# A change to a kernel

A Trainium2 kernel in raw Bass. Each change is traced through the code before it is run; then its result is given, and at the end why.

## The inputs

From the reference program:

~~~python
kernel_name = 'mk_early_fusion_embed_d1_tok_img512_r4_3cd7f2'
~~~

The reference program's inputs, by name, type and shape:

~~~text
x: float32 [8, 3, 224, 224]
x_txt: int32 [8, 512]
L0_tok_w: float32 [128, 768]
L0_tok_b: float32 [128]
L0_txt_w: float32 [50257, 128]
L0_attn_Wqkv: float32 [128, 384]
L0_attn_Wpos: float32 [128, 128]
L0_attn_u_bias: float32 [8, 16]
L0_attn_v_bias: float32 [8, 16]
L0_attn_Wproj: float32 [128, 128]
L0_attn_bproj: float32 [128]
L0_ffn_fc1_w: float32 [512, 128]
L0_ffn_fc1_b: float32 [512]
L0_ffn_fc2_w: float32 [64, 512]
L0_ffn_fc2_b: float32 [64]
~~~

## The kernel

This version passes the check below. Parts that the changes do not touch are left out, as marked.

~~~python
from contextlib import ExitStack
import concourse.bass as bass
from concourse import mybir
F32 = mybir.dt.float32
BF16 = mybir.dt.bfloat16
I32 = mybir.dt.int32
ALU = mybir.AluOpType
ACT = mybir.ActivationFunctionType
AXIS_X = mybir.AxisListType.X
BATCH = 8
CH = 128
HEADS = 8
DH = CH // HEADS
IMG = 196
TXT = 512
SEQ = IMG + TXT
TILES = 6
TP = SEQ // TILES
HALF = SEQ // 2
KP = 6
HID = 512
LOW = CH // 2
EPS = 1e-5
SCALE = DH**-0.5
GROUP = 4
ROWS = 120
STEPS = 6
SLOTS = 6
Q_PARTS = (0, 0, 0, 1, 1, 2)
K_PARTS = (0, 1, 2, 0, 1, 0)
PACKED = SLOTS * DH
EXTRA = 3
VW = 32
UNITS = HEADS // GROUP
def rows_of(t):
    return min(ROWS, SEQ - t * ROWS)
class Tally:
    def __init__(self, sem, per, before=0):
        self.sem, self.per, self.before, self.n = sem, per, before, 0
    def start(self, it):
        self.base, self.n = it * self.per + self.before, 0
    def inc(self, instruction):
        instruction.then_inc(self.sem, 1)
        self.n += 1
        return self.base + self.n
    def close(self):
        assert self.n == self.per, (self.n, self.per)
def alone(eng):
    eng.nop(nofuse=True)
def tiles3(ap, width):
    return ap[:, :, 0:3 * width].rearrange("p a (b c) -> p a b c", b=3)
def spread(ap, n):
    return ap.unsqueeze(2).broadcast_to([ap.shape[0], ap.shape[1], n])
def spread_to(ap, shape, axis):
    return ap.unsqueeze(axis).broadcast_to(shape)
SIDE = {"emb": 1, "emb_turn": 2, "norm_turn": 2, "proj": 4, "v": 2, "heads": 3, "back": 2, "out": 2,
        "low": 1, "fc1": 4, "fc2": 1}
HALF_TILES = TILES // 2
CHUNKS = HID // 128
LOWS = TILES // 2
SPLITS = (0, 1)
SPLIT_Q, SPLIT_K = SPLITS
SLOTS_U = STEPS * GROUP
SLOTS_B = UNITS * SLOTS_U
HALF_Q = STEPS // 2 * ROWS
STEPS_B = UNITS * STEPS
THIRD = 2 * GROUP
THIRDS_U = SLOTS_U // THIRD
THIRDS_B = UNITS * THIRDS_U
LEAD = 20
LAG = 2
PV_FROM = 2
COLS = 2 * ROWS
PAIR = 2
RAW_RING = 4
PAIRS_B = SLOTS_B // PAIR
SHIFT_RING = 3
EARLY_EMB, EARLY_TURN, EARLY_SQUARE = 4, 6, 14
FIN_STEPS = 8
PRESETS = RAW_RING + 2 * UNITS
AT_PROJ = (4, 5, 27, 29)
AT_HEADS = (9, 10, 11)
AT_BACK = (13, 14)
AT_OUT = (16, 17)
AT_LOW = 26
AT_FC1 = (28, 30, 32, 33)
AT_EMB = (34, 35)
AT_EMB_TURN = (36, 37)
AT_FC2 = (38, 39, 40, 41, 42, 43)
AT_V = (44, 45)
AT_NORM_TURN = (46, 47)
AT_FIRST = (6, 29)
AT_REST = (7, 30)
AT_SECOND = (8, 31)
AT_LAST = (9, 32)
AT_FIN_MEAN, AT_FIN_SQUARE, AT_FIN_VAR, AT_FIN_LOW = 18, 20, 22, 25
AT_GELU = 34
AT_MEAN, AT_SQUARE, AT_VAR = 38, 40, 42
def count(b, per, n):
    value = b * per + n
    return None if isinstance(value, int) and value <= 0 else value
def exists(b, n=0, per=1):
    return not isinstance(b, int) or 0 <= b * per + n < BATCH * per
def layer(nc, io, out):
    dram = {name: nc.dram_tensor("scratch_" + name, shape, dt, kind="Internal").ap() for name, shape, dt in (
        ("raw", (UNITS, GROUP, SEQ * (SEQ + 1)), F32),
    )}
    with ExitStack() as ctx:
        def sb(name, shape, dt=F32):
            return ctx.enter_context(nc.sbuf_tensor("s_" + name, shape, dt))
        def psum(name, shape, dt=F32):
            return ctx.enter_context(nc.psum_tensor(name, shape, dt))
        def sem(name):
            return ctx.enter_context(nc.semaphore(name))
# ... lines 115 to 175 left out
        ps_key = psum("ps_key", [128, 2, 512])
# ... lines 177 to 181 left out
        def three(width, bank=None):
            bank = ps_side[:] if bank is None else bank
            return bank[:, 0:3 * width].rearrange("p (b c) -> p b c", b=3)
# ... lines 185 to 194 left out
        pos_scored = sem("pos_scored")
        pos_read = sem("pos_read")
        key_scored = sem("key_scored")
        summed = sem("summed")
# ... lines 199 to 221 left out
        def reached(job, b, i=0):
            return count(b, SIDE[job], i + 1)
        block = ctx.enter_context(nc.Block())
        @block.sync
        def _(sp):
            def load_pack(dst, src, parts_of, g, at, arrived):
                for s, part in enumerate(parts_of):
                    sp.dma_start(dst[s * DH:(s + 1) * DH, :, at], src[g * GROUP * DH:(g + 1) * GROUP * DH, part, at]
                                 ).then_inc(arrived, 16)
            def load_q(b, g, half):
                used_by = SLOTS_U * (g - UNITS) + SLOTS_U // 2 * (half + 1)
                if (used := count(b, SLOTS_B, used_by)) is not None:
                    sp.wait_ge(key_scored, used)
                    alone(sp)
                sp.wait_ge(third_part, count(b, 2, 2))
                alone(sp)
                at = slice(0, HALF_Q) if half == 0 else slice(HALF_Q, SEQ)
                load_pack(q_pack[g], parts[SPLIT_Q], Q_PARTS, g, at, q_in[g][half])
            def load_k(b, g):
                if (used := count(b, SLOTS_B, SLOTS_U * (g - 1))) is not None:
                    sp.wait_ge(key_scored, used)
                    alone(sp)
                sp.wait_ge(third_part, count(b, 2, 3))
                alone(sp)
                load_pack(k_pack[g], parts[SPLIT_K], K_PARTS, g, slice(0, SEQ), k_in[g])
            def load_shifted(b, k):
                g, t = k // STEPS % UNITS, k % STEPS
                if (used := count(b, SLOTS_B, GROUP * (k - SHIFT_RING + 1))) is not None:
                    sp.wait_ge(turned, used)
                alone(sp)
                last = 2 * (k + (1 if t < STEPS - 1 else 0)) + 1
                for w in range(last - RAW_RING + 1, last + 1):
                    sp.wait_ge(raw_stored[w % RAW_RING], count(b, 16 * PAIRS_B // RAW_RING, 16 * (w // RAW_RING + 1)))
                    alone(sp)
                rows = dram["raw"][g, :, SEQ:SEQ * (SEQ + 1)].rearrange("h (n m) -> n h m", m=SEQ)
                sp.dma_start(shifted[k % SHIFT_RING][0:rows_of(t)], rows[t * ROWS:t * ROWS + rows_of(t)]
                             ).then_inc(shifted_in[k % SHIFT_RING], 16)
# ... lines 259 to 281 left out
            def batch(b):
                for k in range(STEPS_B):
                    if exists(b, (k + SHIFT_RING - 1) // STEPS, UNITS):
                        load_shifted(b, k + SHIFT_RING - 1)
                    if k == 0 and not (isinstance(b, int) and b == 0):
                        load_q(b, 1, 1)
                    if k == 1:
                        load_k(b, 1)
                    if k == 3 and exists(b + 1):
                        load_q(b + 1, 0, 0)
                    if k == 6 and exists(b + 1):
                        load_q(b + 1, 0, 1)
                    if k == 9 and exists(b + 1):
                        load_q(b + 1, 1, 0)
                        load_k(b + 1, 0)
# ... lines 297 to 302 left out
        def _(pool):
# ... lines 304 to 322 left out
            def keep_h(b):
                pool.wait_ge(emptied["emb_turn"], reached("emb_turn", b, 1))
                if (used := count(b, 1, 0)) is not None:
                    pool.wait_ge(h_moved, used)
                alone(pool)
                pool.tensor_copy(h_next[:], h[:]).then_inc(h_kept, 1)
            def move_h(b):
                pool.wait_ge(h_kept, count(b, 1, 1))
                if (used := count(b, 1, 0)) is not None:
                    pool.wait_ge(biased, used)
                alone(pool)
                pool.tensor_copy(h_now[:], h_next[:]).then_inc(h_moved, 1)
            def inverse_root(b, src, ready, dst, done):
                pool.wait_ge(ready, count(b, 1, 1))
                pool.tensor_tensor(dst[:], src[:], minus_half[:], ALU.pow).then_inc(done, 1)
            def spread_v(b, g):
                pool.wait_ge(emptied["v"], reached("v", b, 1))
                if (used := count(b, THIRDS_B, THIRDS_U * (g - 1))) is not None:
                    pool.wait_ge(weighed, used)
                alone(pool)
                pool.tensor_copy(v_ones[g][:, :, :, 0:DH],
                                 v_rows[:, :, g * GROUP * DH:(g + 1) * GROUP * DH]
                                 .rearrange("p j (h d) -> p j h d", h=GROUP)).then_inc(v_spread, 1)
            def add_bias(b):
                pool.wait_ge(h_moved, count(b, 1, 1))
                pool.tensor_tensor(fin_h[:], h_now[:], spread_to(b_proj[:], [TP, TILES, CH], 1),
                                   ALU.add).then_inc(biased, 1)
            def store_result(b):
                pool.wait_ge(result_ok, count(b, 1, 1))
                alone(pool)
                pool.dma_start(out[b].rearrange("(p j) c -> p j c", j=TILES), fin_h[:]
                               ).then_inc(result_stored, 16)
                pool.wait_ge(result_stored, count(b, 16, 16))
            def center(b):
                pool.wait_ge(mean_step, count(b, 2, 2))
                if (used := count(b, 1, -2)) is not None:
                    pool.wait_ge(low_ok, used)
                    pool.wait_ge(both_ok, used)
                pool.tensor_tensor(normed, h[:], spread(mean[:], CH), ALU.subtract).then_inc(centered_ok, 1)
            def normalize(b):
                inverse_root(b, var, var_ok, rstd, rstd_ok)
                pool.wait_ge(rstd_ok, count(b, 1, 1))
                pool.tensor_tensor(normed, normed, spread(rstd[:], CH), ALU.mult).then_inc(normed_ok, 1)
            def fin_center(b):
                pool.wait_ge(fin_step, count(b, FIN_STEPS, 5))
                pool.tensor_tensor(heads, fin_h[:], spread(fin_mean[:], CH), ALU.subtract
                                   ).then_inc(fin_centered, 1)
            def fin_normalize(b):
                inverse_root(b, fin_var, fin_var_ok, fin_rstd, fin_rstd_ok)
                pool.wait_ge(fin_rstd_ok, count(b, 1, 1))
                pool.tensor_tensor(normed, heads, spread(fin_rstd[:], CH), ALU.mult).then_inc(fin_normed, 1)
                pool.wait_ge(fin_normed, count(b, 1, 1))
                pool.tensor_tensor(fin_h[:], fin_h[:], normed, ALU.add).then_inc(both_ok, 1)
# ... lines 376 to 387 left out
            center(1)
            normalize(1)
            pool.wait_ge(finish_consts_in, 16 * 7)
            def batch(b):
                before, next_, after = exists(b - 1), exists(b + 1), exists(b + 2)
                if before:
                    add_bias(b - 1)
                move_h(b)
                if next_:
                    keep_h(b + 1)
                if after:
                    gather(b + 2)
                spread_v(b, 1)
                if before:
                    fin_center(b - 1)
                    fin_normalize(b - 1)
                if after:
                    center(b + 2)
                    normalize(b + 2)
                if before:
                    store_result(b - 1)
                if next_:
                    spread_v(b + 1, 0)
            batch(0)
            with pool.Fori(1, BATCH - 2) as b:
                batch(b)
            batch(BATCH - 2)
            batch(BATCH - 1)
            add_bias(BATCH - 1)
            fin_center(BATCH - 1)
            fin_normalize(BATCH - 1)
            store_result(BATCH - 1)
        @block.tensor
        def _(pe):
            side = {"emptied": None}
            def fill(job, b, i=0, bank=None):
                if bank is not None:
                    return bank
                if side["emptied"] is not None:
                    pe.wait_ge(*side["emptied"])
                side["emptied"] = (emptied[job], reached(job, b, i))
                return ps_side[:]
            def embed(b, half):
                if half == 0:
                    fill("emb", b)
                    pe.wait_ge(patches_in, count(b, 16, 16))
                for c in range(half * KP // 2, (half + 1) * KP // 2):
                    last = pe.matmul(ps_side[:, 0:IMG], tok_w[:, c, :], patches[:, c, :],
                                     start=(c == 0), stop=(c == KP - 1))
                if half == 1:
                    last.then_inc(filled["emb"], 1)
            def turn_embedding(b, a):
                fill("emb_turn", b, a)
                pe.wait_ge(emptied["emb"], reached("emb", b))
                alone(pe)
                for i in range(3):
                    j = 3 * a + i
                    n = (IMG - j + TILES - 1) // TILES
                    last = pe.transpose(three(CH)[0:n, i, :], emb_t[:, j:IMG:TILES], ident[:])
                last.then_inc(filled["emb_turn"], 1)
            def turn_normed(b, a):
                fill("norm_turn", b, a)
                pe.wait_ge(normed_ok, count(b, 1, 1))
                for i in range(3):
                    last = pe.transpose(three(TP)[:, i, :], normed[:, 3 * a + i, :], ident[0:TP, 0:TP])
                last.then_inc(filled["norm_turn"], 1)
            def project(b, i):
                fill("proj", b, i)
                pe.wait_ge(emptied["norm_turn"], reached("norm_turn", b, 1))
                m, a = i // 2, i % 2
                pe.matmul(ps_side[:, 0:HALF], w_qkv[:, m * CH:(m + 1) * CH],
                          normed_t[:, a * HALF:(a + 1) * HALF], start=True, stop=True).then_inc(filled["proj"], 1)
            def project_v(b, a):
                fill("v", b, a)
                pe.wait_ge(emptied["norm_turn"], reached("norm_turn", b, 1))
                for i in range(3):
                    last = pe.matmul(three(CH)[0:TP, i, :], normed_t[:, 3 * a + i:SEQ:TILES],
                                     w_qkv[:, 2 * CH:3 * CH], start=True, stop=True)
                last.then_inc(filled["v"], 1)
            def turn_heads(b, c, bank=None):
                bank = fill("heads", b, c, bank)
                pe.wait_ge(out_read, count(b, THIRDS_B, THIRDS_B))
                for i in range(2):
                    for g in range(UNITS):
                        at = (i * UNITS + g) * 128
                        last = pe.transpose(bank[0:TP, at:at + 128], out_t[g][:, 2 * c + i:SEQ:TILES], ident[:])
                last.then_inc(filled["heads"], 1)
            def turn_back(b, a, bank=None):
                bank = fill("back", b, a, bank)
                pe.wait_ge(emptied["heads"], reached("heads", b, 2))
                for i in range(3):
                    last = pe.transpose(three(TP, bank)[:, i, :], heads[:, 3 * a + i, :], ident[0:TP, 0:TP])
                last.then_inc(filled["back"], 1)
            def project_out(b, a, bank=None):
                bank = fill("out", b, a, bank)
                pe.wait_ge(emptied["back"], reached("back", b, 1))
                for i in range(3):
                    last = pe.matmul(three(CH, bank)[0:TP, i, :], heads_n[:, 3 * a + i, :], w_proj[:],
                                     start=True, stop=True)
                last.then_inc(filled["out"], 1)
            def turn_low(b, bank=None):
                bank = fill("low", b, 0, bank)
                pe.wait_ge(low_ok, count(b, 1, 1))
                alone(pe)
                for s in range(LOWS):
                    last = pe.transpose(bank[0:LOW, s * TP:(s + 1) * TP], low[:, s, :], ident[0:TP, 0:TP])
                last.then_inc(filled["low"], 1)
            def widen(b, c, bank=None):
                bank = fill("fc1", b, c, bank)
                pe.wait_ge(emptied["low"], reached("low", b))
                pe.matmul(bank[:, 0:LOWS * TP], w_up[:, c * 128:(c + 1) * 128], low_t[:],
                          start=True, stop=True).then_inc(filled["fc1"], 1)
            def narrow(b, i):
                s, half = i // 2, i % 2
                if i == 0:
                    fill("fc2", b)
                    pe.wait_ge(activated, count(b, 1, 1))
                for c in range(half * CHUNKS // 2, (half + 1) * CHUNKS // 2):
                    last = pe.matmul(ps_side[0:TP, s * LOW:(s + 1) * LOW], hidden[:, c, s * TP:(s + 1) * TP],
                                     fc2_t[:, c, :], start=(c == 0), stop=(c == CHUNKS - 1))
                if i == 2 * LOWS - 1:
                    last.then_inc(filled["fc2"], 1)
            def score_positions(b, n, bank=ps_pos, before=0):
                g, t, hh = n // SLOTS_U % UNITS, n // GROUP % STEPS, n % GROUP
                if t in (0, STEPS // 2) and hh == 0:
                    pe.wait_ge(q_in[g][t // (STEPS // 2)], count(b, 16 * SLOTS, 16 * SLOTS * (n // SLOTS_B + 1)))
                if (used := count(b, SLOTS_B, n - before)) is not None:
                    pe.wait_ge(pos_read, used)
                rows = rows_of(t)
                for a in range(2):
                    last = pe.matmul(bank[0:rows, a, 0:HALF], q_pack[g][:, hh, t * ROWS:t * ROWS + rows],
                                     pos_pack[:, g * GROUP + hh, a * HALF:(a + 1) * HALF], start=True, stop=True)
                last.then_inc(pos_scored, 1)
            def score_keys(b, n):
                g, t, hh = n // SLOTS_U, n // GROUP % STEPS, n % GROUP
                if t == 0 and hh == 0:
                    pe.wait_ge(k_in[g], count(b, 16 * SLOTS, 16 * SLOTS))
                if (used := count(b, SLOTS_B, n)) is not None:
                    pe.wait_ge(summed, used)
                rows = rows_of(t)
                for a in range(2):
                    last = pe.matmul(ps_key[0:rows, a, 0:HALF], q_pack[g][0:PACKED, hh, t * ROWS:t * ROWS + rows],
                                     k_pack[g][:, hh, a * HALF:(a + 1) * HALF], start=True, stop=True)
                last.then_inc(key_scored, 1)
            def turn(b, n):
                t, hh = n // GROUP % STEPS, n % GROUP
                rows = rows_of(t)
                pe.wait_ge(lowered, count(b, SLOTS_B, n + 1))
                if (used := count(b, SLOTS_B, n)) is not None:
                    pe.wait_ge(expd, used)
                for j in range(TILES):
                    last = pe.transpose(tiles3(ps_turn, ROWS)[0:TP, j // 3, j % 3, 0:rows],
                                        shifted[n // GROUP % SHIFT_RING][0:rows, hh, j:SEQ:TILES],
                                        ident[0:rows, 0:rows])
                last.then_inc(turned, 1)
            def weigh(b, m, j):
                u = m // THIRDS_U
                cols_ = rows_of(m * 2 % STEPS) + rows_of(m * 2 % STEPS + 1)
                if j == 0:
                    pe.wait_ge(expd, count(b, SLOTS_B, THIRD * (m + 1)))
                    if (used := count(b, THIRDS_B, m)) is not None:
                        pe.wait_ge(out_read, used)
                    pe.wait_ge(v_spread, count(b, UNITS, u + 1))
                for hh in range(GROUP):
                    last = pe.matmul(ps_out[hh * VW:(hh + 1) * VW, 0:cols_], v_ones[u % UNITS][:, j, hh, :],
                                     probs_t[m % 2][0:TP, hh, j, 0:cols_], start=(j == 0), stop=(j == TILES - 1))
                if j == TILES - 1:
                    last.then_inc(weighed, 1)
            def tail(b, n):
                if exists(b, n - LAG, SLOTS_B):
                    turn(b, n - LAG)
                j = n % THIRD - PV_FROM
                if 0 <= j < TILES and exists(b, n - THIRD, SLOTS_B):
                    weigh(b, n // THIRD - 1, j)
            def side_jobs(b, n):
                before, next_, after = exists(b - 1), exists(b + 1), exists(b + 2)
                if next_ and n in AT_PROJ:
                    project(b + 1, AT_PROJ.index(n))
                if before and n in AT_HEADS:
                    turn_heads(b - 1, AT_HEADS.index(n))
                if before and n in AT_BACK:
                    turn_back(b - 1, AT_BACK.index(n))
                if before and n in AT_OUT:
                    project_out(b - 1, AT_OUT.index(n))
                if after and n in AT_EMB:
                    embed(b + 2, AT_EMB.index(n))
                if after and n in AT_EMB_TURN:
                    turn_embedding(b + 2, AT_EMB_TURN.index(n))
                if before and n == AT_LOW:
                    turn_low(b - 1)
                if before and n in AT_FC1:
                    widen(b - 1, AT_FC1.index(n))
                if before and n in AT_FC2:
                    narrow(b - 1, AT_FC2.index(n))
                if next_ and n in AT_V:
                    project_v(b + 1, AT_V.index(n))
                if after and n in AT_NORM_TURN:
                    turn_normed(b + 2, AT_NORM_TURN.index(n))
            def batch(b):
                for n in range(SLOTS_B):
                    if exists(b, n + LEAD, SLOTS_B):
                        score_positions(b, n + LEAD)
                    score_keys(b, n)
                    tail(b, n)
                    side_jobs(b, n)
            pe.wait_ge(consts_in, 16 * 3)
            for half in range(2):
                embed(0, half)
            pe.wait_ge(more_consts_in, 16 * 5)
            for a in range(2):
                last = pe.matmul(ps_pos[:, a, 0:HALF], w_pos, pe_t[:, a * HALF:(a + 1) * HALF],
                                 start=True, stop=True)
            last.then_inc(pos_projected, 1)
            for a in range(2):
                turn_embedding(0, a)
            pe.wait_ge(no_bias, 1)
            pe.wait_ge(first_part, 1)
            for a in range(2):
                last = pe.matmul(ps_turn[0:HEADS, a, 0:HALF], v_less_u, rest[:, a * HALF:(a + 1) * HALF],
                                 start=True, stop=True)
            last.then_inc(bias_made, 1)
            pe.wait_ge(finish_consts_in, 16 * 7)
            pe.matmul(ps_key[0:LOW, 0, :], interp_t, fc1_t, start=True, stop=True).then_inc(up_done, 1)
            for a in range(2):
                turn_normed(0, a)
            for i in range(4):
                project(0, i)
            for a in range(2):
                project_v(0, a)
            pe.wait_ge(pos_in, 16 * (UNITS * SLOTS + EXTRA))
            pe.wait_ge(presets, PRESETS)
            pe.wait_ge(up_ok, 1)
            for n in range(LEAD):
                score_positions(0, n, (ps_pos, ps_key)[n % 2], before=1)
                if n in (EARLY_EMB, EARLY_EMB + 1):
                    embed(1, n - EARLY_EMB)
                if n in (EARLY_TURN, EARLY_TURN + 1):
                    turn_embedding(1, n - EARLY_TURN)
                if n >= LEAD - 2:
                    turn_normed(1, n - LEAD + 2)
            batch(0)
            with pe.Fori(1, BATCH - 2) as b:
                side["emptied"] = (emptied["norm_turn"], reached("norm_turn", b + 1, 1))
                batch(b)
            side["emptied"] = (emptied["norm_turn"], reached("norm_turn", BATCH - 1, 1))
            batch(BATCH - 2)
            batch(BATCH - 1)
            last_b = BATCH - 1
            for n in range(SLOTS_B, SLOTS_B + THIRD):
                tail(last_b, n)
            pe.wait_ge(summed, BATCH * SLOTS_B)
            for c in range(3):
                turn_heads(last_b, c, free[c])
            for a in range(2):
                turn_back(last_b, a, free[(3, 0)[a]])
            for a in range(2):
                project_out(last_b, a, free[1 + a])
            turn_low(last_b, free[3])
            for c in range(CHUNKS):
                widen(last_b, c, free[c])
            for c in range(CHUNKS):
                pe.wait_ge(activated, last_b + c + 1)
                for s in range(LOWS):
                    last = pe.matmul(free_fc2[s][0:TP, 0:LOW], hidden[:, c, s * TP:(s + 1) * TP],
                                     fc2_t[:, c, :], start=(c == 0), stop=(c == CHUNKS - 1))
            last.then_inc(filled["fc2"], 1)
        @block.scalar
        def _(act):
            def bias_embedding(b):
                act.wait_ge(filled["emb"], reached("emb", b))
                if (used := reached("emb_turn", b - 1, 1)) is not None:
                    act.wait_ge(filled["emb_turn"], used)
                act.activation(emb_t[:], ps_side[:, 0:IMG], ACT.Identity,
                               bias=cols[:, 0:1]).then_inc(emptied["emb"], 1)
            def square(b):
                act.wait_ge(centered_ok, count(b, 1, 1))
                act.activation(squares, normed, ACT.Square).then_inc(squared, 1)
            def take_normed(b, a):
                act.wait_ge(filled["norm_turn"], reached("norm_turn", b, a))
                if (used := count(b, 4, 0)) is not None:
                    act.wait_ge(filled["proj"], used)
                if (used := count(b, 2, 0)) is not None:
                    act.wait_ge(filled["v"], used)
                act.activation(normed_t[:].rearrange("c (p a b) -> c a b p", a=2, b=3)[:, a], three(TP),
                               ACT.Copy).then_inc(emptied["norm_turn"], 1)
            def take_projection(b, i):
                act.wait_ge(filled["proj"], reached("proj", b, i))
                if i == 0:
                    act.wait_ge(filled["norm_turn"], reached("norm_turn", b, 1))
                if i == 2:
                    if (used := count(b, 1, -1)) is not None:
                        act.wait_ge(fin_normed, used)
                m, a = i // 2, i % 2
                act.activation((q_x, k_x)[m][:, a * HALF:(a + 1) * HALF], ps_side[:, 0:HALF],
                               ACT.Copy).then_inc(emptied["proj"], 1)
            def first(b, t):
                if (used := count(b, 16 * SLOTS, 0)) is not None:
                    for packed in (q_in[0] + q_in[1], k_in)[t]:
                        act.wait_ge(packed, used)
                elif t == SPLIT_K:
                    act.wait_ge(pos_in, 16 * (UNITS * SLOTS + EXTRA))
                act.wait_ge(emptied["proj"], reached("proj", b, (1, 3)[t]))
                act.activation(parts[t][:, 0, :], (q_x, k_x)[t], ACT.Identity, bias=(cols[:, 1:2], 0.0)[t]
                               ).then_inc(first_part, 1)
            def second(b, t):
                act.wait_ge(rest_ok, count(b, 2, 1 + t + 1))
                act.activation(parts[t][:, 1, :], rest, ACT.Copy).then_inc(second_part, 1)
            def take_v(b, a):
                act.wait_ge(filled["v"], reached("v", b, a))
                if (used := count(b, UNITS, 0)) is not None:
                    act.wait_ge(v_spread, used)
                act.activation(v_rows[:, 3 * a:3 * a + 3, :], three(CH)[0:TP], ACT.Copy
                               ).then_inc(emptied["v"], 1)
            def take_back(b, a, bank=None):
                act.wait_ge(filled["back"], reached("back", b, a))
                act.activation(heads_n[:, 3 * a:3 * a + 3, :], three(TP, bank), ACT.Copy
                               ).then_inc(emptied["back"], 1)
            def fin_square(b):
                act.wait_ge(fin_centered, count(b, 1, 1))
                if exists(b + 2):
                    act.wait_ge(rest_ok, count(b, 2, 1 + 5))
                act.activation(normed, heads, ACT.Square).then_inc(fin_squared, 1)
            def take_low(b, bank=ps_side):
                act.wait_ge(filled["low"], reached("low", b))
                act.activation(low_t[:], bank[0:LOW, 0:LOWS * TP], ACT.Copy).then_inc(emptied["low"], 1)
            def gelu(b):
                act.wait_ge(emptied["fc1"], reached("fc1", b, 3))
                act.activation(hidden[:], hidden[:], ACT.Gelu).then_inc(activated, 1)
            def read_positions(b, n, bank=ps_pos):
                w, t, hh = n // PAIR, n // GROUP % STEPS, n % PAIR
                if hh == 0:
                    if (used := count(b, 16 * PAIRS_B // RAW_RING, 16 * (w // RAW_RING))) is not None:
                        act.wait_ge(raw_stored[w % RAW_RING], used)
                act.wait_ge(pos_scored, count(b, SLOTS_B, n + 1))
                rows = rows_of(t)
                act.activation(raw[w % RAW_RING][0:rows, hh, 1:SEQ + 1].rearrange("p (a n) -> p a n", a=2),
                               bank[0:rows, :, 0:HALF], ACT.Copy).then_inc(pos_read, 1)
            def store_raw(b, w):
                g, t, half = w // (2 * STEPS) % UNITS, w // 2 % STEPS, w % 2
                rows = dram["raw"][g].rearrange("h (n w) -> n h w", w=SEQ + 1)[t * ROWS:t * ROWS + rows_of(t)]
                act.wait_ge(pos_read, count(b, SLOTS_B, PAIR * (w + 1)))
                alone(act)
                act.dma_start(rows[:, PAIR * half:PAIR * (half + 1)], raw[w % RAW_RING][0:rows_of(t)]
                              ).then_inc(raw_stored[w % RAW_RING], 16)
            def exponentials(b, n):
                m, t, hh = n // THIRD, n // GROUP % STEPS, n % GROUP
                rows = rows_of(t)
                act.wait_ge(turned, count(b, SLOTS_B, n + 1))
                if n % THIRD == 0:
                    if (used := count(b, THIRDS_B, m - 1)) is not None:
                        act.wait_ge(weighed, used)
                at = t % 2 * ROWS
                act.activation(probs_t[m % 2][0:TP, hh, :, at:at + rows].rearrange("p (a b) n -> p a b n", a=2),
                               tiles3(ps_turn, ROWS)[0:TP, :, :, 0:rows], ACT.Exp, scale=SCALE).then_inc(expd, 1)
            def read_out(b, m):
                g, k = m // THIRDS_U % UNITS, m * 2 % STEPS
                cols_ = rows_of(k) + rows_of(k + 1)
                act.wait_ge(weighed, count(b, THIRDS_B, m + 1))
                if k == 0:
                    if (used := count(b, 3, 3 * (m // THIRDS_B))) is not None:
                        act.wait_ge(filled["heads"], used)
                act.activation(out_t[g][:, k * ROWS:k * ROWS + cols_], ps_out[:, 0:cols_],
                               ACT.Copy).then_inc(out_read, 1)
            def tail(b, n):
                if exists(b, n - LAG, SLOTS_B):
                    exponentials(b, n - LAG)
                if n % THIRD == 0 and exists(b, n - 2 * THIRD, SLOTS_B):
                    read_out(b, n // THIRD - 2)
            def side_jobs(b, n):
                before, next_, after = exists(b - 1), exists(b + 1), exists(b + 2)
                if next_ and n in AT_PROJ:
                    take_projection(b + 1, AT_PROJ.index(n))
                if next_ and n in AT_FIRST:
                    first(b + 1, AT_FIRST.index(n))
                if next_ and n in AT_SECOND:
                    second(b + 1, AT_SECOND.index(n))
                if before and n in AT_BACK:
                    take_back(b - 1, AT_BACK.index(n))
                if next_ and n in AT_V:
                    take_v(b + 1, AT_V.index(n))
                if after and n == AT_EMB[-1]:
                    bias_embedding(b + 2)
                if before and n == AT_FIN_SQUARE:
                    fin_square(b - 1)
                if before and n == AT_LOW:
                    take_low(b - 1)
                if after and n == AT_SQUARE:
                    square(b + 2)
                if before and n == AT_GELU:
                    gelu(b - 1)
                if after and n in AT_NORM_TURN:
                    take_normed(b + 2, AT_NORM_TURN.index(n))
            def batch(b):
                for n in range(SLOTS_B):
                    if exists(b, n + LEAD, SLOTS_B):
                        read_positions(b, n + LEAD)
                    tail(b, n)
                    if n % PAIR == PAIR - 1 and exists(b, n + LEAD, SLOTS_B):
                        store_raw(b, (n + LEAD) // PAIR)
                    side_jobs(b, n)
            act.wait_ge(consts_in, 16 * 3)
            bias_embedding(0)
            act.wait_ge(pos_projected, 1)
            pos_x = rest.rearrange("c (a n) -> c a n", a=2)
            act.activation(parts[1][:, 0, :].rearrange("c (a n) -> c a n", a=2), ps_pos[:, :, 0:HALF],
                           ACT.Copy)
            act.activation(pos_x, ps_pos[:, :, 0:HALF], ACT.Copy).then_inc(first_part, 1)
            act.wait_ge(rest_ok, 1)
            act.activation(parts[1][:, 1, :], pos_rest, ACT.Copy).then_inc(second_part, 1)
            act.wait_ge(bias_made, 1)
            act.activation(bias_x.rearrange("c (a n) -> c a n", a=2), ps_turn[0:HEADS, :, 0:HALF], ACT.Copy)
            act.activation(bias_parts[:, 0, :].rearrange("c (a n) -> c a n", a=2), ps_turn[0:HEADS, :, 0:HALF],
                           ACT.Copy).then_inc(bias_parted, 1)
            square(0)
            act.wait_ge(up_done, 1)
            act.activation(w_up[:], ps_key[0:LOW, 0, :], ACT.Copy, scale=0.5).then_inc(up_ok, 1)
            for a in range(2):
                take_normed(0, a)
            for i in range(2):
                take_projection(0, i)
            first(0, SPLIT_Q)
            second(0, SPLIT_Q)
            for i in range(2, 4):
                take_projection(0, i)
            first(0, SPLIT_K)
            second(0, SPLIT_K)
            for a in range(2):
                take_v(0, a)
            act.wait_ge(presets, PRESETS)
            for n in range(LEAD):
                read_positions(0, n, (ps_pos, ps_key)[n % 2])
                if n % PAIR == PAIR - 1:
                    store_raw(0, n // PAIR)
                if n == EARLY_EMB + 1:
                    bias_embedding(1)
                if n == EARLY_SQUARE:
                    square(1)
                if n >= LEAD - 2:
                    take_normed(1, n - LEAD + 2)
            batch(0)
            with act.Fori(1, BATCH - 2) as b:
                batch(b)
            batch(BATCH - 2)
            batch(BATCH - 1)
            last_b = BATCH - 1
            for n in range(SLOTS_B, SLOTS_B + THIRD + 1):
                tail(last_b, n)
            for a in range(2):
                take_back(last_b, a, free[(3, 0)[a]])
            fin_square(last_b)
            take_low(last_b, free[3])
            for c in range(CHUNKS):
                act.wait_ge(filled["fc1"], reached("fc1", last_b, c))
                act.activation(hidden[:, c, :], free[c][:, 0:LOWS * TP], ACT.Gelu,
                               bias=fc1_b[:, c:c + 1]).then_inc(activated, 1)
        @block.vector
        def _(dve):
            means = Tally(mean_step, 2)
            fin = Tally(fin_step, FIN_STEPS)
            def place_embedding(b, a):
                dve.wait_ge(gathered, count(b, 16 * TILES, 16 * TILES))
                dve.wait_ge(filled["emb_turn"], reached("emb_turn", b, a))
                whole = IMG // TILES
                if a == 0:
                    last = dve.tensor_copy(h[0:whole + 1, 0:3, :], three(CH)[0:whole + 1])
                else:
                    dve.tensor_copy(h[0:whole, 3:6, :], three(CH)[0:whole])
                    rest_tiles = IMG % TILES - 3
                    last = dve.tensor_copy(h[whole:whole + 1, 3:3 + rest_tiles, :],
                                           three(CH)[whole:whole + 1, 0:rest_tiles])
                last.then_inc(emptied["emb_turn"], 1)
            def means_of(b):
                means.start(b)
                dve.wait_ge(emptied["emb_turn"], reached("emb_turn", b, 1))
                m = means.inc(dve.reduce_sum(total[:], h[:], AXIS_X))
                dve.wait_ge(mean_step, m)
                means.inc(dve.tensor_scalar(mean[:], total[:], 1.0 / CH, None, ALU.mult))
                means.close()
            def variance(b):
                dve.wait_ge(squared, count(b, 1, 1))
                dve.reduce_sum(total[:], squares, AXIS_X).then_inc(var_step, 1)
                dve.wait_ge(var_step, count(b, 1, 1))
                dve.tensor_scalar(var[:], total[:], 1.0 / CH, EPS, ALU.mult, ALU.add).then_inc(var_ok, 1)
            def take_rest(b, t):
                dve.wait_ge(first_part, count(b, 2, 1 + t + 1))
                dve.wait_ge(third_part, count(b, 2, 1 + t))
                if t == SPLIT_K:
                    ins = dve.tensor_tensor(rest, k_x, parts[t][:, 0, :], ALU.subtract)
                else:
                    ins = dve.scalar_tensor_tensor(out=rest, in0=q_x, scalar=cols[:, 1:2], in1=parts[t][:, 0, :],
                                                   op0=ALU.add, op1=ALU.subtract)
                ins.then_inc(rest_ok, 1)
            def third(b, t):
                dve.wait_ge(second_part, count(b, 2, 1 + t + 1))
                dve.tensor_tensor(parts[t][:, 2, :], rest, parts[t][:, 1, :], ALU.subtract
                                  ).then_inc(third_part, 1)
            def divide_heads(b, c, bank=ps_side):
                if c == 0:
                    fin.start(b)
                if c > 0:
                    dve.wait_ge(emptied["heads"], reached("heads", b, c - 1))
                dve.wait_ge(filled["heads"], reached("heads", b, c))
                src = bank[0:TP].rearrange("p (x w) -> p x w", w=VW)
                m = fin.inc(dve.reciprocal(inv[:], src[:, :, DH]))
                dve.wait_ge(fin_step, m)
                dve.tensor_tensor(heads[:, 2 * c:2 * c + 2, :].rearrange("p j (x d) -> p (j x) d", d=DH),
                                  src[:, :, 0:DH], spread(inv[:], DH), ALU.mult).then_inc(emptied["heads"], 1)
            def add_projection(b, a, bank=None):
                dve.wait_ge(biased, count(b, 1, 1))
                dve.wait_ge(filled["out"], reached("out", b, a))
                dve.tensor_tensor(fin_h[:, 3 * a:3 * a + 3, :], fin_h[:, 3 * a:3 * a + 3, :],
                                  three(CH, bank)[0:TP], ALU.add).then_inc(emptied["out"], 1)
            def fin_means(b):
                dve.wait_ge(emptied["out"], reached("out", b, 1))
                m = fin.inc(dve.reduce_sum(fin_total[:], fin_h[:], AXIS_X))
                dve.wait_ge(fin_step, m)
                fin.inc(dve.tensor_scalar(fin_mean[:], fin_total[:], 1.0 / CH, None, ALU.mult))
            def fin_variance(b):
                dve.wait_ge(fin_squared, count(b, 1, 1))
                m = fin.inc(dve.reduce_sum(fin_total[:], normed, AXIS_X))
                dve.wait_ge(fin_step, m)
                dve.tensor_scalar(fin_var[:], fin_total[:], 1.0 / CH, EPS, ALU.mult, ALU.add
                                  ).then_inc(fin_var_ok, 1)
            def low_band(b):
                dve.wait_ge(fin_normed, count(b, 1, 1))
                y = normed.rearrange("p (s r) c -> p s r c", r=2)
                m = fin.inc(dve.tensor_tensor(pairs, y[:, :, 0, :], y[:, :, 1, :], ALU.add))
                dve.wait_ge(fin_step, m)
                z = pairs.rearrange("p s (c e) -> p s c e", e=2)
                dve.tensor_tensor(low[:], z[:, :, :, 0], z[:, :, :, 1], ALU.add).then_inc(low_ok, 1)
            def take_fc1(b, c):
                dve.wait_ge(filled["fc1"], reached("fc1", b, c))
                dve.tensor_scalar(hidden[:, c, :], ps_side[:, 0:LOWS * TP], fc1_b[:, c:c + 1], None,
                                  ALU.add).then_inc(emptied["fc1"], 1)
            def result(b, banks=None):
                dve.wait_ge(filled["fc2"], reached("fc2", b))
                if banks is None:
                    last = dve.tensor_tensor(delta[:], ps_side[0:TP, 0:LOWS * LOW].rearrange(
                        "p (s c) -> p s c", s=LOWS), spread_to(fc2_b[:], [TP, LOWS, LOW], 1), ALU.add)
                else:
                    for s in range(LOWS):
                        last = dve.tensor_tensor(delta[:, s, :], banks[s][0:TP, 0:LOW], fc2_b[:], ALU.add)
                last.then_inc(emptied["fc2"], 1)
                dve.wait_ge(emptied["fc2"], reached("fc2", b))
                dve.wait_ge(low_ok, count(b, 1, 1))
                m = fin.inc(dve.scalar_tensor_tensor(out=delta[:], in0=low[:], scalar=-0.5, in1=delta[:],
                                                     op0=ALU.mult, op1=ALU.add))
                dve.wait_ge(fin_step, m)
                dve.wait_ge(both_ok, count(b, 1, 1))
                for r in range(2):
                    quads = fin_h[:].rearrange("p (s r) c -> p s r c", r=2)[:, :, r, :].rearrange(
                        "p s (c e) -> p s c e", e=2)
                    change = delta[:].unsqueeze(3).broadcast_to([TP, LOWS, LOW, 2])
                    last = dve.scalar_tensor_tensor(out=quads, in0=change, scalar=0.5, in1=quads,
                                                    op0=ALU.mult, op1=ALU.add)
                last.then_inc(result_ok, 1)
                fin.close()
            def sum_and_lower(b, n):
                k, t, hh = n // GROUP, n // GROUP % STEPS, n % GROUP
                rows, tile = rows_of(t), shifted[k % SHIFT_RING]
                if hh == 0:
                    dve.wait_ge(shifted_in[k % SHIFT_RING],
                                count(b, 16 * STEPS_B // SHIFT_RING, 16 * (k // SHIFT_RING + 1)))
                dve.wait_ge(key_scored, count(b, SLOTS_B, n + 1))
                alone(dve)
                both = tile[0:rows, hh, :].rearrange("p (a n) -> p a n", a=2)
                dve.tensor_tensor_reduce(out=both, in0=ps_key[0:rows, :, 0:HALF], in1=both, scale=1.0,
                                         scalar=-3.0e38, op0=ALU.add, op1=ALU.max,
                                         accum_out=top[0:rows, hh:hh + 1]).then_inc(summed, 1)
                dve.wait_ge(summed, count(b, SLOTS_B, n + 1))
                dve.tensor_scalar(tile[0:rows, hh, :], tile[0:rows, hh, :], top[0:rows, hh:hh + 1], None,
                                  ALU.subtract).then_inc(lowered, 1)
            def side_jobs(b, n):
                before, next_, after = exists(b - 1), exists(b + 1), exists(b + 2)
                if next_ and n in AT_REST:
                    take_rest(b + 1, AT_REST.index(n))
                if next_ and n in AT_LAST:
                    third(b + 1, AT_LAST.index(n))
                if before and n in AT_HEADS:
                    divide_heads(b - 1, AT_HEADS.index(n))
                if before and n in AT_OUT:
                    add_projection(b - 1, AT_OUT.index(n))
                if before and n == AT_FIN_MEAN:
                    fin_means(b - 1)
                if before and n == AT_FIN_VAR:
                    fin_variance(b - 1)
                if after and n in AT_EMB_TURN:
                    place_embedding(b + 2, AT_EMB_TURN.index(n))
                if before and n == AT_FIN_LOW:
                    low_band(b - 1)
                if after and n == AT_MEAN:
                    means_of(b + 2)
                if before and n in AT_FC1:
                    take_fc1(b - 1, AT_FC1.index(n))
                if after and n == AT_VAR:
                    variance(b + 2)
                if before and n == AT_FC2[-1]:
                    result(b - 1)
            def batch(b):
                for n in range(SLOTS_B):
                    sum_and_lower(b, n)
                    side_jobs(b, n)
# ... lines 990 to 1032 left out
def position_table(np):
    pos = np.arange(SEQ, dtype=np.float32)[:, None]
    div = np.exp(np.arange(0, CH, 2, dtype=np.float32) * (-np.log(np.float32(10000.0)) / np.float32(CH)))
    ang = pos * div
    return np.stack([np.sin(ang), np.cos(ang)], axis=-1).reshape(SEQ, CH).T
def interpolation(np):
    pos = np.linspace(0.0, 1.0, CH, dtype=np.float32) * np.float32(LOW - 1)
    i0 = np.clip(np.floor(pos).astype(np.int32), 0, LOW - 2)
    w = pos - i0.astype(np.float32)
    m = np.zeros((CH, LOW), np.float32)
    m[np.arange(CH), i0] = np.float32(1.0) - w
    m[np.arange(CH), i0 + 1] += w
    return m
def by_head(np, bias):
    columns = np.zeros((UNITS, DH, GROUP, HEADS), np.float32)
    for head in range(HEADS):
        columns[head // GROUP, :, head % GROUP, head] = np.asarray(bias)[head]
    return columns.reshape(CH, HEADS)
def channel_first(np, a):
    a = np.asarray(a)
    return a.reshape(*a.shape[:-1], UNITS, GROUP, DH).swapaxes(-1, -2).reshape(a.shape)
def kernel(**inputs):
# ... lines 1055 to 1088 left out
    io = {name: nc.dram_tensor(name, a.shape, mybir.dt.from_np(a.dtype), kind="ExternalInput").ap()
          for name, a in arrays.items()}
    out = nc.dram_tensor("out", (BATCH, SEQ, CH), F32, kind="ExternalOutput").ap()
# ... lines 1092 to 1094 left out
~~~

## The check

Each version is built for the chip and then run in the instruction-level simulator with its race detector on. The run must end, and the outputs must be finite and agree with the reference within bounds. A version can fail by a data race, a semaphore race, a deadlock, NaN or inf, wrong values, a read of memory that it has not written, or a refusal by the build. The simulator fills memory that was never written with NaN and refuses most reads of bytes that still belong to an earlier tile.

## Change 1, to the kernel above

~~~diff
--- before.py
+++ after.py
@@ -585,10 +585,14 @@
                     turn_normed(b + 2, AT_NORM_TURN.index(n))
             def batch(b):
                 for n in range(SLOTS_B):
+                    score_keys(b, n)
+                    if exists(b, n - LAG, SLOTS_B):
+                        turn(b, n - LAG)
                     if exists(b, n + LEAD, SLOTS_B):
                         score_positions(b, n + LEAD)
-                    score_keys(b, n)
-                    tail(b, n)
+                    j = n % THIRD - PV_FROM
+                    if 0 <= j < TILES and exists(b, n - THIRD, SLOTS_B):
+                        weigh(b, n // THIRD - 1, j)
                     side_jobs(b, n)
             pe.wait_ge(consts_in, 16 * 3)
             for half in range(2):
@@ -779,9 +783,9 @@
                     take_normed(b + 2, AT_NORM_TURN.index(n))
             def batch(b):
                 for n in range(SLOTS_B):
+                    tail(b, n)
                     if exists(b, n + LEAD, SLOTS_B):
                         read_positions(b, n + LEAD)
-                    tail(b, n)
                     if n % PAIR == PAIR - 1 and exists(b, n + LEAD, SLOTS_B):
                         store_raw(b, (n + LEAD) // PAIR)
                     side_jobs(b, n)
~~~

### Trace

1. The diff by hunk.
- PE `batch`: the order per `n` was `score_positions(n+20)`, `score_keys(n)`, `tail`. It becomes `score_keys(n)`, `turn(n-2)`, `score_positions(n+20)`, `weigh`. It touches `ps_key`, `ps_turn`, `ps_pos`, `ps_out` and `key_scored`, `turned`, `pos_scored`, `weighed`.
- ACT `batch`: `tail(b, n)` moves ahead of `read_positions(b, n + LEAD)`. It touches `probs_t`, `out_t`, `raw` and `expd`, `out_read`, `pos_read`.
- No tile, shape or count changes; the closing loops still call `tail`.

2. PE, steady trip, b=1, n=10. `score_keys` waits `summed` ≥ 58, so DVE has read slot 57 from `ps_key`. `turn(8)` waits `lowered` ≥ 57 and `expd` ≥ 56. `score_positions(30)` waits `pos_read` ≥ 78, and its `ps_pos` reader is ACT. Each bank keeps its own wait, so ordinary trips do not depend on the old order.

3. Can the new order hang? `summed` for slot n-1 needs `shifted` step k=(n-1)//4, whose load waits for raw pairs up to 2(k+1)+1, that is positions up to 4k+7. At most that is n+6, while positions up to n+19 have been issued in earlier trips. `turn(n-2)` needs slot n-2 lowered, which needs `score_keys(n-2)`, issued earlier. ACT's `exponentials(n-2)` waits `turned` n-1, which PE now issues before `score_positions(n+20)`. Both engines moved the same way and no cycle appears. `read_out` at n=16 waits `weighed` for third 0, whose last `weigh` (j=5) is at n=15, earlier. Closed.

4. DRAM `raw` reuse: position n+20 overwrites the same unit's slot n-28 of one batch earlier. `score_keys(n)` waits `summed` ≥ n on the running count, which lies beyond the load of n-28; it now sits directly ahead of `score_positions(n+20)`. The order is kept.

5. First trip, b=0, n=0. Who used `ps_key` last? The prologue runs `score_positions(0, n, (ps_pos, ps_key)[n % 2], before=1)` for n=0..19. Slot 19 is odd, so it is written to `ps_key`. Its wait is `count(b, SLOTS_B, n - before)` = 18, so `pos_read` ≥ 18: reads 0 to 17 are done. ACT's `read_positions(0, 19, ps_key)` raises `pos_read` to 20.

6. In the old order `batch(0)` began with `score_positions(0, 20)`, where `before=0` gives `pos_read` ≥ 20. That wait stood in the PE queue before `score_keys(0, 0)` and covered the read of slot 19. Now `score_keys(0, 0)` is first. Its own wait is `count(0, 48, 0)`, which is `None`, so `summed` is not waited for. The only wait left is `k_in[0]` ≥ 96.

7. Could anything else order it?
- `turn_normed(1, 1)` at prologue n=19 goes through `fill`, which waits `emptied["norm_turn"]` for (1, 0), value 3. ACT's `take_normed(1, 0)` runs at its n=18, before `read_positions(0, 19)`. That covers read 18 only.
- `normed_ok` comes from Pool for batch 1, fed by `squared`, which ACT raised at n=14.
- `k_in[0]` comes from SP's `load_k(0, 0)`, which waits `third_part` ≥ 3, from DVE's `third(0, SPLIT_K)`, fed by ACT's `second(0, SPLIT_K)`, before ACT's `LEAD` loop. SP's prologue is left out in part, but loading steps 0 and 1 needs raw pairs only up to 5, while slot 19 is in pair 9. `load_shifted` for step 3, the first to need pair 9, is called in `batch` at k=1.
Nothing in the printed lines puts read 19 before the PE write.

8. The collision: `score_keys(0, 0)` writes `ps_key[0:120, a, 0:354]` for both banks. `read_positions(0, 19)` has t=4, so it reads rows 0:120 of the same banks and columns. The Trainium skill's PSUM page says a TensorE write beside a ScalarE read on one bank and quadrant raises `PSUM_COLLISION` and the hardware does not arbitrate. PE may also overwrite slot 19's scores before ACT copies them, so wrong values would follow. DVE's `sum_and_lower(0, 0)` is ordered after `key_scored` only and so may touch these banks beside ACT too.

9. ACT hunk on its own: at b=0, n=0 and 1 `tail` does nothing. Later `exponentials` waits `turned`, and `read_positions` keeps `raw_stored` and `pos_scored`. `store_raw` still follows its `read_positions`. Nothing new here.

10. Weighing: no hang or refusal precedes it. The missing order between ACT's read of slot 19 in `ps_key` and PE's first key score exists on every schedule, since no wait joins them. The race detector should report it at the prologue-to-`batch(0)` handover; wrong values are only its consequence. The forecast is a data race.

Verdict before the run: it fails with a data race (chance of passing: 4 in 100).

### Result

The version failed with a data race.

~~~text
PsumBankConflict: PSUM bank conflict (core 0): PE WRITE(ps_key) and the earlier Activation READ(ps_key) both use PSUM bank 2, partitions 0-31, and nothing orders them: the earlier instruction is Activation instruction #52 and engine PE is only synchronized with Activation instructions through #51.
Prior Instruction I-5432 : ACT Activation wait:S[pos_scored]>=20 out=[dt.float32@s_raw1_set+710:[[1418, 120], [1, 708]]] in=[dt.float32@ps_key_set:[[1024, 120], [512, 2], [1, 354]], 0, 1, 0] func=ActivationFunctionType.Copy  update:S[pos_read]++1
Current Instruction I-1383 :  PE Matmult wait:S[k_in0]>=96 out=[dt.float32@ps_key_set:[[1024, 120], [1, 354]]] in=[dt.bfloat16@s_k_pack0_set:[[2832, 96], [1, 354]], dt.bfloat16@s_q_pack0_set:[[2832, 96], [1, 120]]] start_tensor_calc=True stop_tensor_calc=True tile_size=(128, 128) tile_position=(0, 0) 
~~~

## Trying a fix

Step 6 found this: I-5432, waiting `pos_scored` >= 20, is Activation #52, the read of slot 19. I-1383 is `score_keys(0, 0)`, waiting `k_in0` >= 96, while PE knows Activation only through #51. The handover must supply `pos_read` >= 20.

~~~diff
--- before.py
+++ after.py
@@ -630,4 +630,5 @@
                 if n >= LEAD - 2:
                     turn_normed(1, n - LEAD + 2)
+            pe.wait_ge(pos_read, LEAD)
             batch(0)
             with pe.Fori(1, BATCH - 2) as b:
~~~

The added wait puts ACT's read 19, which makes `pos_read` 20, before the first key matmul. Position 19 is already issued, so ACT can reach that count without a later PE instruction. No count changes, and later key scores wait on `summed`. Two waits ahead of one matmul already occur in `score_keys`. The reordered turns and `raw` reuse keep their own waits, so only a hidden fault elsewhere remains as a risk. Chance of passing: 93 in 100.

The patched version passed the check.

The run confirms that a wait for `pos_read` ≥ 20 ahead of `batch(0)` orders the handover and that the check finds no second fault; a chip was not tried. The patch cures the fault. It keeps the new instruction order in both hunks and gives up only the overlap of `score_keys(0, 0)` with read 19, which the passing kernel did not have either. The ACT hunk was never run alone.

## Why change 1 failed

Two engines on one PSUM bank and quadrant need an order between them, reads included; the rule comes from the message and the Trainium skill's PSUM page. Before the change, `score_positions(0, 20)` stood first on the PE queue, and its wait covered `score_keys(0, 0)` too. A chip would go wrong when the accesses overlap, and even without overlap PE could overwrite slot 19 before its copy. Not run on a chip.

The trace in hindsight. Steps 5 to 7 decided it: slot 19 in `ps_key`, the lost `pos_read` ≥ 20, and no other printed wait covering read 19. Two details are false, though neither touches the verdict. Step 8 says `sum_and_lower(0, 0)` is ordered after `key_scored` only, but at `hh == 0` it also waits `shifted_in[0]` ≥ 16; that load needs raw pairs only up to 3, so it does not cover read 19. Step 4 says `score_keys(n)` sits directly ahead of `score_positions(n+20)`, but `turn(n-2)` stands between them; the order it argues for holds.

Recounted: `count(0, 48, 18)` = 18; `reached("norm_turn", 1, 0)` = 3; step 3 of the shifted loads needs pair 9; position n+20 reuses n−28.

Step 7 leaned partly on SP's prologue, which is left out, for early shifted loads; the message settles that nothing there ordered the pair. Step 8's DVE access beside ACT was a possibility, not run in isolation; in the patched version the new wait precedes the matmuls that raise `key_scored`, so it is absent. The pass supports steps 3, 4 and 9 in the simulator only.

To carry over. When instructions on one in-order queue are swapped, list for each access, in the steady trips and in the first, the waits it inherited from the instructions formerly ahead of it. Look hardest where its own wait is `None` and a prologue used the same memory for something else.
